# A change to a kernel

A Trainium2 kernel in raw Bass. Each change is traced through the code before it is run; then its result is given, and at the end why.

## The inputs

From the reference program:

~~~python
kernel_name = 'mk_gnn_resnorm_d1_gnn_r8_f50dca'
_drawn_inputs = setup_inputs
def setup_inputs(seed: int=0):
    np.random.seed(seed)
    _w = jnp.asarray
    def _rec_inputs():
        import jax
        import jax.numpy as jnp
        _gk = jax.random.key(seed)
        x = -0.0001006 + 1 * jax.random.normal(jax.random.fold_in(_gk, 1), (6250, 96), jnp.float32)
        src = jax.random.randint(jax.random.fold_in(_gk, 2), (100000,), 0, 6250, jnp.int32)
        dst = jnp.minimum((6250 * jax.random.uniform(jax.random.fold_in(_gk, 3), (100000,)) ** 2.0).astype(jnp.int32), 49999)
        _o = jnp.argsort(dst, stable=True)
        src = src[_o]
        dst = dst[_o]
        edge_attr_96 = 5.93493e-05 + 1.00006 * jax.random.normal(jax.random.fold_in(_gk, 11), (100000, 96), jnp.float32)
        return (x, src, dst, edge_attr_96)
    x, src, dst, edge_attr_96 = _rec_inputs()
    def _L0_gnn_setup():
        import jax, jax.numpy as jnp
        import numpy as np
        N_NODES = 6250
        N_EDGES = 100000
        IN_DIM = 96
        NUM_HEADS = 8
        HEAD_DIM = IN_DIM // NUM_HEADS
        key = jax.random.key(seed)
        ks = jax.random.split(key, 11)
        s = 1.0 / np.sqrt(IN_DIM)
        return {'x': jax.random.normal(ks[0], (N_NODES, IN_DIM), dtype=jnp.float32), 'edge_index': jax.random.randint(ks[1], (2, N_EDGES), 0, N_NODES, dtype=jnp.int64), 'edge_attr': jax.random.normal(ks[2], (N_EDGES, IN_DIM), dtype=jnp.float32), 'Wq': jax.random.normal(ks[3], (IN_DIM, IN_DIM), dtype=jnp.float32) * s, 'bq': jax.random.normal(ks[4], (IN_DIM,), dtype=jnp.float32) * s, 'Wk': jax.random.normal(ks[5], (IN_DIM, IN_DIM), dtype=jnp.float32) * s, 'bk': jax.random.normal(ks[6], (IN_DIM,), dtype=jnp.float32) * s, 'We': jax.random.normal(ks[7], (IN_DIM, IN_DIM), dtype=jnp.float32) * s, 'be': jax.random.normal(ks[8], (IN_DIM,), dtype=jnp.float32) * s, 'Wv': jax.random.normal(ks[9], (IN_DIM, IN_DIM), dtype=jnp.float32) * s, 'bv': jax.random.normal(ks[10], (IN_DIM,), dtype=jnp.float32) * s}
    _L0_gnn_all = _L0_gnn_setup()
    _L0_gnn_in = {k: v for k, v in _L0_gnn_all.items() if k in ('Wq', 'bq', 'Wk', 'bk', 'We', 'be', 'Wv', 'bv')}
    del _L0_gnn_all
    return {'x': x, 'src': src, 'dst': dst, 'edge_attr_96': edge_attr_96, 'L0_gnn_Wq': _L0_gnn_in['Wq'], 'L0_gnn_bq': _L0_gnn_in['bq'], 'L0_gnn_Wk': _L0_gnn_in['Wk'], 'L0_gnn_bk': _L0_gnn_in['bk'], 'L0_gnn_We': _L0_gnn_in['We'], 'L0_gnn_be': _L0_gnn_in['be'], 'L0_gnn_Wv': _L0_gnn_in['Wv'], 'L0_gnn_bv': _L0_gnn_in['bv']}
def setup_inputs(seed=0):
    import zlib
    import numpy as np
    out = dict(_drawn_inputs(seed))
    spreads = {}
    factors = {}
    for name, (base, spread) in spreads.items():
        noise = np.random.default_rng([zlib.crc32(name.encode()), seed]).standard_normal(out[name].shape)
        drawn = base * np.exp(spread * noise) if base else spread * noise
        out[name] = jnp.asarray(drawn.astype(out[name].dtype))
    for name, factor in factors.items():
        out[name] = (out[name] * factor).astype(out[name].dtype)
    return out
~~~

## The kernel

This version passes the check below. Parts that the changes do not touch are left out, as marked.

~~~python
import math
from contextlib import ExitStack
import numpy as np
import concourse.bass as bass
from concourse import mybir
F32 = mybir.dt.float32
BF16 = mybir.dt.bfloat16
I32 = mybir.dt.int32
U32 = mybir.dt.uint32
ALU = mybir.AluOpType
ACT = mybir.ActivationFunctionType
AX_X = mybir.AxisListType.X
P = 128
N_NODES, N_EDGES = 6250, 100000
HEADS, HEAD_DIM = 8, 12
DIM = HEADS * HEAD_DIM
SUMS = DIM + HEADS
EPS_Z, EPS_NORM, CLIP = 1e-6, 1e-5, 5.0
GROUP_TILES = 4
GROUP = GROUP_TILES * P
GROUPS = -(-N_EDGES // GROUP)
TILES = -(-N_EDGES // P)
EDGES_PADDED = GROUPS * GROUP
PAIRS = GROUPS // 2
QUAD = 4
QUADS = GROUPS // QUAD
WINDOW = 80
EARLY = 8
IN_FLIGHT = 8
NODE_TILES = -(-N_NODES // P)
TABLE_TILES = NODE_TILES + 1
TABLE_ROWS = TABLE_TILES * P
STAGE = 10
STAGES = TABLE_TILES // STAGE
RING_TILES, UNITS_IN_RING = 20, 4
UNIT_FIRST = [*(t + u for t in range(0, TABLE_TILES, 10) for u in (0, 6)), TABLE_TILES]
UNITS = len(UNIT_FIRST) - 1
KVQ = 3 * DIM
X_PARTS = 10
X_PARTS_FROM, X_PARTS_EVERY = 16, 4
SPAN = 512
SPANS = -(-(N_NODES + 1) // SPAN)
ACC_NODES = SPANS * SPAN
FINAL_TILES = 4
STEP_NODES = FINAL_TILES * P
LAST_TILES = 3
FIRST_TILES = [*range(0, NODE_TILES - LAST_TILES, FINAL_TILES), NODE_TILES - LAST_TILES, NODE_TILES]
STEPS = len(FIRST_TILES) - 1
FINAL_RING = 3
KV_RING, EA_RING, REL_RING, QWIN_RING, PICK_RING, MSG_RING = 16, 8, 8, 8, 4, 4
QE_RING = 3
GENERAL, WINDOWED, STREAMED = 0, 1, 2
IN_RANGE = "the least of node numbers below N_NODES, and of N_NODES where edges are padded"
FINISHED_AFTER = [math.ceil(N_EDGES / GROUP * math.sqrt(first * P / N_NODES) + 0.4) for first in FIRST_TILES[1:STEPS]]
TURNED, WEIGHED, SUMMED, ADDED = 2, 3, 5, 5
LAG_TRANSPOSE, LAG_DIVIDE, LAG_RSTD, LAG_SHIFT, LAG_NORMALISE = 7, 7, 8, 9, 10
STREAMED_STEPS = sum(after + LAG_NORMALISE < GROUPS + ADDED for after in FINISHED_AFTER)
def tiles_of(group):
    return min(GROUP_TILES, TILES - group * GROUP_TILES)
def edges_in(tile):
    return min(P, N_EDGES - tile * P)
def steps_at(group, lag, streamed):
    return [s for s in range(STREAMED_STEPS) if FINISHED_AFTER[s] + lag == group] if streamed else []
def node_bank(step, streamed):
    return (FINISHED_AFTER[step] if streamed and step < STREAMED_STEPS else step) % 2
def in_drain(step, streamed):
    return streamed and step >= STREAMED_STEPS - 1
def steps_left(streamed):
    return range(STREAMED_STEPS if streamed else 0, STEPS)
def tiles_in(step):
    return FIRST_TILES[step + 1] - FIRST_TILES[step]
def stores_of(step):
    first, n = FIRST_TILES[step], tiles_in(step)
    whole = min(n, N_NODES // P - first)
    return [(0, whole, P)] * (whole > 0) + [(whole, 1, N_NODES % P)] * (whole < n)
def stores_before(step):
    return sum(len(stores_of(s)) for s in range(step % FINAL_RING, step, FINAL_RING))
def build(nc, xT, x_rows, src_cols, dst_cols, dst_rows, eaT, weights, biases, ones, out):
    assert GROUPS % QUAD == 0 and TABLE_TILES % STAGE == 0 and STAGE % 2 == 0
    assert all(UNIT_FIRST[u + UNITS_IN_RING] == UNIT_FIRST[u] + RING_TILES for u in range(UNITS - UNITS_IN_RING))
    assert all(first % 2 == 0 for first in UNIT_FIRST)
    assert N_NODES + WINDOW <= ACC_NODES and N_NODES + P <= TABLE_ROWS + 1
    assert all(FIRST_TILES[step] == min(step * FINAL_TILES, NODE_TILES - LAST_TILES)
               for step in range(STREAMED_STEPS + 1))
    assert X_PARTS_FROM + X_PARTS * X_PARTS_EVERY < FINISHED_AFTER[0]
    assert EA_RING == REL_RING == QWIN_RING and WINDOW <= P
    assert PICK_RING > ADDED - WEIGHED and MSG_RING >= ADDED - TURNED and QE_RING > TURNED
    assert FINISHED_AFTER[STREAMED_STEPS - 2] + LAG_DIVIDE < GROUPS + 1 == FINISHED_AFTER[STREAMED_STEPS - 1] + LAG_DIVIDE
# ... lines 89 to 92 left out
    kv_table = nc.dram_tensor("kv_table", [TABLE_ROWS, 2 * DIM], F32).ap()
    q_table = nc.dram_tensor("q_table", [TABLE_ROWS, DIM], F32).ap()
    rel_rows_dram = nc.dram_tensor("rel_rows_dram", [GROUPS, GROUP], BF16).ap()
    base_dram = nc.dram_tensor("base_dram", [GROUPS], F32).ap()
    span_dram = nc.dram_tensor("span_dram", [GROUPS], F32).ap()
    with ExitStack() as ctx:
        def sb(name, shape, dt):
            return ctx.enter_context(nc.sbuf_tensor(name, shape, dt))
        def two_banks(name):
            return ctx.enter_context(nc.psum_tensor(name, [P, 2, 512], F32))
        def sem(name):
            return ctx.enter_context(nc.semaphore(name))
# ... lines 105 to 107 left out
        neg_part = sb("neg_part", [P, 1], F32)
        ident = sb("ident", [P, P], F32)
        eps_norm = sb("eps_norm", [P, 1], F32)
        x_both = sb("x_both", [P, TABLE_ROWS], F32)
        x_t = x_both[0:DIM + 1, :]
        x_n = x_both[:, 0:TABLE_TILES * DIM].rearrange("p (t d) -> p t d", d=DIM)
        w_all = sb("w_all", [P, 4 * DIM], F32)
        w_kvq, w_kv = w_all[0:DIM + 1, 0:KVQ], w_all[0:DIM + 1, 0:2 * DIM]
        w_q, w_e = w_all[0:DIM + 1, 2 * DIM:KVQ], w_all[:, KVQ:4 * DIM]
        early_t = sb("early_t", [DIM + 1, 2, GROUP], F32)
        node_stage = sb("node_stage", [P, RING_TILES, KVQ], F32)
        stage_row = node_stage[:].rearrange("p t d -> p (t d)")
        result_cols, msg_cols = 2 * FINAL_RING * FINAL_TILES * DIM, MSG_RING * GROUP_TILES * SUMS
        results = stage_row[:, 0:result_cols].rearrange(
# ... lines 122 to 147 left out
        kv = sb("kv", [P, KV_RING, GROUP_TILES, 2 * DIM], F32)
# ... lines 149 to 174 left out
        ps_eq, ps_qe, ps_seg, ps_dve = banks[0:3], banks[3:5], banks[5:7], banks[7]
        ps_early_kv, ps_early_t = banks[0:4], banks[6:8]
        window_iota = ps_dve[:, 0:WINDOW]
        score = ps_dve[:, 2 * P:2 * P + 2 * GROUP_TILES * HEADS].rearrange(
            "p (b t h) -> p b t h", b=2, t=GROUP_TILES)
        weight = ps_dve[:, 3 * P:3 * P + GROUP_TILES * HEADS].rearrange("p (t h) -> p t h", t=GROUP_TILES)
        l_x = [sem(f"l_x{i}") for i in range(STAGES)]
        l_w = sem("l_w")
        l_src_early = sem("l_src_early")
        l_src = sem("l_src")
        l_rows = sem("l_rows")
        l_dst = sem("l_dst")
        l_xn = sem("l_xn")
        c_xones = sem("c_xones")
        c_ones = sem("c_ones")
        c_ones_ea = sem("c_ones_ea")
# ... lines 191 to 204 left out
        x_mm = sem("x_mm")
# ... lines 206 to 212 left out
        e_kv = [sem(f"e_kv{i}") for i in range(IN_FLIGHT)]
# ... lines 214 to 220 left out
        e_kq = sem("e_kq")
        e_copy = sem("e_copy")
        e_qe = sem("e_qe")
        e_turn = sem("e_turn")
# ... lines 225 to 228 left out
        e_msg = sem("e_msg")
# ... lines 230 to 253 left out
        f_y_last = sem("f_y_last")
        f_out = [sem(f"f_out{i}") for i in range(FINAL_RING)]
        def landing_of(group, t):
            return e_kv[(group * GROUP_TILES + t) % IN_FLIGHT]
        def landed(tile):
            return e_kv[tile % IN_FLIGHT], 16 * (tile // IN_FLIGHT + 1)
        def node_sums(step, streamed):
            bank = ps_eq[step - (STREAMED_STEPS - 1)] if in_drain(step, streamed) else ps_seg[node_bank(step, streamed)]
            return bank[:, WINDOW:WINDOW + FINAL_TILES * SUMS]
        early_cols = EARLY * GROUP_TILES
        kv_store = kv_table.rearrange("(t p) d -> p t d", p=P)
        q_store = q_table.rearrange("(t p) d -> p t d", p=P)
        def path_of(eng):
            eng.wait_ge(r_ready, 1)
            return eng.value_load(path_i[0:1, 0:1], min_val=GENERAL, max_val=STREAMED)
        def bases_of(engine, quad):
            return nc.values_load_multi_w_load_instructions(
                base_i[0:1, quad * QUAD:(quad + 1) * QUAD], engines=[engine], min_val=0, max_val=N_NODES,
                skip_runtime_bounds_check_because=IN_RANGE)[1]
        def all_tables_stored(eng):
            for i in range(UNITS_IN_RING):
                eng.wait_ge(d_table[i], 32 * len(range(i, UNITS, UNITS_IN_RING)))
        def by_path(eng, path, windowed, general):
# ... lines 277 to 285 left out
        def _(sp):
# ... lines 287 to 312 left out
            def load_features(group):
                slot = group % EA_RING
                sp.dma_start(ea[0:DIM, slot, :], eaT[:, group * GROUP:(group + 1) * GROUP]).then_inc(e_ea[slot], 16)
# ... lines 316 to 319 left out
            def load_window(group, base):
                sp.dma_start(q_win[0:WINDOW, group % QWIN_RING, :], q_table[bass.ds(base, WINDOW), :]
                             ).then_inc(e_qwin[group % QWIN_RING], 16)
# ... lines 323 to 327 left out
            def store_result(step):
                slot = step % FINAL_RING
                if step < STEPS - 1:
                    sp.wait_ge(f_y, step + 1)
                else:
                    sp.wait_ge(f_y_last, tiles_in(step))
                for tile, n, rows in stores_of(step):
                    first = (FIRST_TILES[step] + tile) * P
                    sp.dma_start(out[first:first + (n - 1) * P + rows, :].rearrange("(t p) d -> p t d", p=rows),
                                 y[0:rows, slot, tile:tile + n, :]).then_inc(f_out[slot], 16)
            def all_stored():
                for slot in range(FINAL_RING):
                    sp.wait_ge(f_out[slot], 16 * sum(len(stores_of(s)) for s in range(slot, STEPS, FINAL_RING)))
            def windowed(streamed):
                all_tables_stored(sp)
                stored = 0
                sp.wait_ge(c_zero, 3)
                for quad in range(QUADS):
                    for group, base in enumerate(bases_of(mybir.EngineType.SP, quad), quad * QUAD):
                        if group >= EA_RING:
                            sp.wait_ge(e_dist, group - REL_RING + 1)
                            load_rows(group)
                            sp.wait_ge(e_q, group - EA_RING + 1)
                            load_features(group)
                        load_window(group, base)
                    while (streamed and stored < STREAMED_STEPS
                           and FINISHED_AFTER[stored] + LAG_NORMALISE < QUAD * (quad - 2)):
                        store_result(stored)
                        stored += 1
                for step in range(stored, STEPS):
                    store_result(step)
                all_stored()
            def general():
                for slot in range(EA_RING):
                    sp.wait_ge(e_ea[slot], 16)
                    sp.wait_ge(e_rel[slot], 16)
                with sp.Fori(0, GROUPS) as group:
                    sp.wait_ge(g_free, group + 1)
                    sp.dma_start(ea[0:DIM, 0, 0:GROUP], eaT[:, bass.ds(group * GROUP, GROUP)]).then_inc(g_ea, 16)
                for step in range(STEPS):
                    store_result(step)
                all_stored()
            by_path(sp, path, windowed, general)
        @block.gpsimd
        def _(pool):
# ... lines 373 to 378 left out
            def gather(rows, table, group, t, semaphore):
                tile = group * GROUP_TILES + t
                n = edges_in(tile)
                pool.indirect_dma_start(rows[0:n, :], None, table,
                                        bass.IndirectOffsetOnAxis(ap=src_idx[0:n, tile:tile + 1], axis=0)
                                        ).then_inc(semaphore, 16)
            def room_for(tile):
                if tile >= IN_FLIGHT:
                    pool.wait_ge(*landed(tile - IN_FLIGHT))
            pool.wait_ge(l_src_early, 16)
            for group in range(EARLY):
                for t in range(GROUP_TILES):
# ... lines 391 to 394 left out
            path = path_of(pool)
            def windowed(streamed):
                for group in range(EARLY, GROUPS):
                    slot = group % KV_RING
                    if group >= KV_RING:
                        pool.wait_ge(e_msg, group - KV_RING + 1)
                    for t in range(tiles_of(group)):
                        room_for(group * GROUP_TILES + t)
                        gather(kv[:, slot, t, :], kv_table, group, t, landing_of(group, t))
            def general():
                pool.wait_ge(l_dst, 16)
                pool.wait_ge(x_kv, 2 * EARLY)
                with pool.Fori(0, GROUPS) as group:
                    pool.wait_ge(g_free, group + 1)
                    cols = bass.ds(group * GROUP_TILES, GROUP_TILES)
                    nc.gpsimd.tensor_copy(g_src[:], src_idx[:, cols]).then_inc(g_idx, 1)
                    nc.gpsimd.tensor_copy(g_dst[:], dst_idx[:, cols]).then_inc(g_idx, 1)
                    pool.wait_ge(g_idx, group * 2 + 2)
                    pool.sem_inc(g_step, 1)
                    for t in range(GROUP_TILES):
                        pool.indirect_dma_start(
                            kv[:, 0, t, :], None, kv_table,
                            bass.IndirectOffsetOnAxis(ap=g_src[:, t:t + 1], axis=0)).then_inc(g_gather, 16)
                        pool.indirect_dma_start(
                            g_q[:, t, :], None, q_table,
                            bass.IndirectOffsetOnAxis(ap=g_dst[:, t:t + 1], axis=0)).then_inc(g_gather, 16)
            by_path(pool, path, windowed, general)
        @block.scalar
        def _(act):
            act.dma_start(rows_i[:], dst_rows).then_inc(l_rows, 16)
            act.dma_start(x_t[DIM:DIM + 1, :], ones[0:1, :]).then_inc(c_xones, 16)
            act.dma_start(dst_idx[:], dst_cols).then_inc(l_dst, 16)
            act.dma_start(early_t[DIM:DIM + 1, :, :], ones[0:1, 0:2 * GROUP]).then_inc(c_ones, 16)
            nc.scalar.preload_act_table_set("natural_log_exp_and_others")
            for pair in range(TABLE_TILES // 2):
                tile = 2 * pair
                if tile in UNIT_FIRST[UNITS_IN_RING:]:
# ... lines 432 to 436 left out
            def early_kv(group):
                for half in range(2):
                    act.wait_ge(x_mm, 2 * group + half + 1)
                    nc.scalar.copy(kv[:, group, 2 * half:2 * half + 2, :],
                                   ps_early_kv[(2 * group + half) % 4][:, 0:4 * DIM].rearrange(
                                       "p (t d) -> p t d", t=2)).then_inc(x_kv, 1)
# ... lines 443 to 445 left out
                early_kv(group)
            act.wait_ge(c_float, 2)
            path = path_of(act)
            def load_x_by_node(part):
                tiles = slice(part * TABLE_TILES // X_PARTS, (part + 1) * TABLE_TILES // X_PARTS)
                act.dma_start(x_n[:, tiles, :], x_rows.rearrange("(t p) d -> p t d", p=P)[:, tiles, :]
                              ).then_inc(l_xn, 16)
            def make_pick_t(group):
                n = tiles_of(group) * P
                slot, b = group % REL_RING, group % 2
                act.wait_ge(e_rel[slot], 16 * (group // REL_RING + 1))
                if group >= 3:
                    act.wait_ge(e_q, group - 2)
                nc.scalar.activation(distance[:, b, 0:n], rel_bc[:, slot, 0:n], ACT.Abs,
                                     bias=neg_part[0:WINDOW, :]).then_inc(e_dist, 1)
                act.wait_ge(e_dist, group + 1)
                nc.scalar.activation(pick_t[0:WINDOW, group % 3, 0:n], distance[:, b, 0:n], ACT.Relu,
                                     bias=1.0, scale=-1.0).then_inc(e_pt, 1)
            def copy_features(group):
                n = tiles_of(group) * P
                act.wait_ge(e_e, group + 1)
                nc.scalar.copy(e_t[:, group % 2, 0:n], ps_eq[2 * group % 3][0:DIM, 0:n]).then_inc(e_copy, 1)
# ... lines 468 to 480 left out
            def normalise(step):
                s, n = step % FINAL_RING, tiles_in(step)
                act.wait_ge(f_shift, step + 1)
                if step >= FINAL_RING:
                    act.wait_ge(f_out[s], 16 * stores_before(step))
                for t in range(n):
                    last = nc.scalar.activation(y[:, s, t, :], h[:, s, t, :], ACT.Identity,
                                                bias=shift[:, s, t:t + 1], scale=rstd[:, s, t:t + 1])
                last.then_inc(f_y, 1)
            def finish_nodes(steps):
                for step in steps:
                    deviations(step)
                    if step < STEPS - 1:
                        normalise(step)
            def windowed(streamed):
                make_pick_t(0)
                for group in range(TURNED + 1):
                    make_pick_t(group + 1)
                    copy_features(group)
                for group in range(GROUPS + ADDED - TURNED):
                    if group + TURNED + 2 < GROUPS:
                        make_pick_t(group + TURNED + 2)
                    if group + TURNED + 1 < GROUPS:
                        copy_features(group + TURNED + 1)
                    if group < GROUPS:
                        exponentials(group)
                    part, between = divmod(group - X_PARTS_FROM, X_PARTS_EVERY)
                    if 0 <= part < X_PARTS and between == 0:
                        load_x_by_node(part)
                    for step in steps_at(group + TURNED, LAG_RSTD, streamed):
                        deviations(step)
                    for step in steps_at(group + TURNED, LAG_NORMALISE, streamed):
                        normalise(step)
                finish_nodes(steps_left(streamed))
            def general():
                for part in range(X_PARTS):
                    load_x_by_node(part)
                with act.Fori(0, GROUPS) as group:
                    act.wait_ge(g_clip, group + 1)
                    nc.scalar.activation(msg[:, 0, :, DIM:SUMS], clipped[:, 0], ACT.Exp).then_inc(g_exp, 1)
                finish_nodes(range(STEPS))
            by_path(act, path, windowed, general)
        @block.vector
        def _(dve):
# ... lines 525 to 595 left out
            def queries_times_features(group):
                n = tiles_of(group) * P
                dve.wait_ge(e_copy, group + 1)
                dve.wait_ge(e_q, group + 1)
                nc.vector.tensor_tensor(qe_t[:, group % QE_RING, 0:n], e_t[:, group % 2, 0:n],
                                        ps_eq[(2 * group + 1) % 3][0:DIM, 0:n], ALU.mult).then_inc(e_qe, 1)
            def times_keys(group):
                n, slot = tiles_of(group), group % KV_RING
                for t in range(n):
                    dve.wait_ge(*landed(group * GROUP_TILES + t))
                if group < EARLY:
                    dve.wait_ge(x_kv, 2 * group + 2)
                dve.wait_ge(e_turn, group + 1)
                nc.vector.tensor_tensor(kq[:, group % 2, 0:n, :], kv[:, slot, 0:n, 0:DIM],
                                        ps_qe[group % 2][:, 0:n * DIM].rearrange("p (t d) -> p t d", t=n),
                                        ALU.mult).then_inc(e_kq, 1)
            def sum_heads(group):
# ... lines 613 to 617 left out
            def clip(group):
                n = tiles_of(group)
                dve.wait_ge(e_sum, group + 1)
                nc.vector.tensor_scalar(clipped[:, group % 2, 0:n, :], score[:, group % 2, 0:n, :],
                                        CLIP, -CLIP, ALU.min, ALU.max).then_inc(e_clip, 1)
# ... lines 623 to 656 left out
                                        z_inv[:, s, 0:n, :].unsqueeze(3).to_broadcast([P, n, HEADS, HEAD_DIM]),
                                        ALU.mult).then_inc(f_div, 1)
            def statistics(step):
                first, n, s = FIRST_TILES[step], tiles_in(step), step % FINAL_RING
                dve.wait_ge(f_div, step + 1)
                nc.vector.tensor_tensor(h[:, s, 0:n, :], h[:, s, 0:n, :], x_n[:, first:first + n, :], ALU.add
                                        ).then_inc(f_hx, 1)
                dve.wait_ge(f_hx, step + 1)
                for t in range(n):
# ... lines 666 to 669 left out
            def divide(step, streamed):
                divisors(step, streamed)
                quotients(step, streamed)
                statistics(step)
# ... lines 674 to 676 left out
            def shifts(step):
                n, s = tiles_in(step), step % FINAL_RING
                dve.wait_ge(f_rstd, step + 1)
                nc.vector.scalar_tensor_tensor(shift[:, s, 0:n], moments[:, s, 0:n, 0], -1.0, rstd[:, s, 0:n],
                                               ALU.mult, ALU.mult).then_inc(f_shift, 1)
# ... lines 682 to 687 left out
                    nc.vector.tensor_scalar(y[:, s, t, :], h[:, s, t, :], moments[:, s, t, 0:1], rstd[:, s, t:t + 1],
                                            ALU.subtract, ALU.mult).then_inc(f_y_last, 1)
            def finish_nodes(steps, streamed):
                dve.wait_ge(l_xn, 16 * X_PARTS)
                for step in steps:
                    divide(step, streamed)
                    if step < STEPS - 1:
                        shifts(step)
                normalise_last()
            def windowed(streamed):
                all_tables_stored(dve)
                for group in range(GROUPS + 1 if streamed else GROUPS + ADDED):
                    if group < GROUPS:
                        queries_times_features(group)
                    if TURNED <= group < GROUPS + TURNED:
                        times_keys(group - TURNED)
                    if WEIGHED <= group < GROUPS + WEIGHED:
                        make_pick(group - WEIGHED)
                    if TURNED <= group < GROUPS + TURNED:
                        sum_heads(group - TURNED)
                    if WEIGHED <= group < GROUPS + WEIGHED:
                        weigh_v(group - WEIGHED)
                    if TURNED <= group < GROUPS + TURNED:
                        clip(group - TURNED)
                    if group >= ADDED:
                        accumulate(group - ADDED)
                    if streamed and group == FINISHED_AFTER[0]:
                        dve.wait_ge(l_xn, 16 * X_PARTS)
                    for step in steps_at(group, LAG_DIVIDE, streamed):
                        divide(step, streamed)
                    for step in steps_at(group, LAG_SHIFT, streamed):
                        shifts(step)
                if streamed:
                    drain()
                else:
                    finish_nodes(steps_left(streamed), streamed)
# ... lines 724 to 744 left out
            def general():
                all_tables_stored(dve)
                dve.wait_ge(x_kv, 2 * EARLY)
                dve.sem_inc(g_free, 1)
                per_group = 6 + SPANS
                with dve.Fori(0, GROUPS) as group:
                    done = [0]
                    def then(instruction):
                        done[0] += 1
                        instruction.then_inc(g_chain, 1)
                        dve.wait_ge(g_chain, group * per_group + done[0])
                    cols = bass.ds(group * GROUP_TILES, GROUP_TILES)
                    then(nc.vector.tensor_copy(g_dst_f[:], dst_f[:, cols]))
                    dve.wait_ge(g_gather, group * (32 * GROUP_TILES) + 32 * GROUP_TILES)
                    then(nc.vector.tensor_tensor(kq[:, 0], g_q[:], kv[:, 0, :, 0:DIM], ALU.mult))
                    dve.wait_ge(g_e, group + 1)
                    then(nc.vector.tensor_tensor(kq[:, 1], kq[:, 0], ps_eq[0][:, 0:GROUP_TILES * DIM].rearrange(
                        "p (t d) -> p t d", t=GROUP_TILES), ALU.mult))
                    then(nc.vector.tensor_reduce(score[:, 0], heads(kq[:, 1]), axis=AX_X, op=ALU.add))
                    then(nc.vector.tensor_scalar(clipped[:, 0], score[:, 0], CLIP, -CLIP, ALU.min, ALU.max))
                    dve.sem_inc(g_clip, 1)
                    dve.wait_ge(g_exp, group + 1)
                    m = msg[:, 0]
                    then(nc.vector.tensor_tensor(
                        heads(m[:, :, 0:DIM]), heads(kv[:, 0, :, DIM:2 * DIM]),
                        m[:, :, DIM:SUMS].unsqueeze(3).to_broadcast([P, GROUP_TILES, HEADS, HEAD_DIM]), ALU.mult))
                    for span in range(SPANS):
                        for t in range(GROUP_TILES):
                            last = nc.vector.tensor_scalar(g_pick[:, t, :], iota[:], float(span * SPAN),
                                                           g_dst_f[:, t:t + 1], ALU.add, ALU.is_equal)
                        last.then_inc(g_pk, 1)
                        dve.wait_ge(g_seg, group * SPANS + (span + 1))
                        nodes = acc_t[:, span * SPAN:(span + 1) * SPAN]
                        then(nc.vector.tensor_tensor(nodes, nodes, ps_seg[0][0:SUMS, :], ALU.add))
                    dve.sem_inc(g_free, 1)
                dve.sem_inc(g_acc, 1)
                finish_nodes(range(STEPS), False)
            by_path(dve, path, windowed, general)
        @block.tensor
        def _(pe):
# ... lines 785 to 838 left out
                    pe.wait_ge(e_copy, group)
                nc.tensor.matmul(ps_eq[(2 * group + 1) % 3][0:DIM, 0:n], q_win[:, slot, :], pick_t[:, group % 3, 0:n],
                                 start=True, stop=True).then_inc(e_q, 1)
            def turn(group):
                if group + TURNED >= GROUPS:
                    pe.wait_ge(e_qe, group + 1)
                if group >= 2:
                    pe.wait_ge(e_kq, group - 1)
                for t in range(tiles_of(group)):
                    last = nc.tensor.transpose(ps_qe[group % 2][:, t * DIM:(t + 1) * DIM],
                                               qe_t[:, group % QE_RING, t * P:(t + 1) * P], ident[0:DIM, 0:DIM])
                last.then_inc(e_turn, 1)
            def segment_sums(group, streamed):
                n = tiles_of(group)
                pe.wait_ge(e_msg, group + 1)
# ... lines 854 to 874 left out
            def windowed(streamed):
                for group in range(GROUPS + SUMMED):
                    if group < GROUPS:
                        features_and_queries(group)
                    if TURNED <= group < GROUPS + TURNED:
                        turn(group - TURNED)
                    for step in steps_at(group, LAG_TRANSPOSE, streamed):
                        pe.wait_ge(e_acc, FINISHED_AFTER[step] + 1)
                        sums_by_node(step, streamed)
                    if group >= SUMMED:
                        segment_sums(group - SUMMED, streamed)
                pe.wait_ge(e_acc, GROUPS)
                sums_left(steps_left(streamed), streamed)
            def general():
                with pe.Fori(0, GROUPS) as group:
                    pe.wait_ge(g_ea, group * 16 + 16)
                    for t in range(GROUP_TILES):
                        last = nc.tensor.matmul(ps_eq[0][:, t * DIM:(t + 1) * DIM], ea[:, 0, t * P:(t + 1) * P],
                                                w_e, start=True, stop=True)
                    last.then_inc(g_e, 1)
                    for span in range(SPANS):
                        pe.wait_ge(g_pk, group * SPANS + (span + 1))
                        for t in range(GROUP_TILES):
                            last = nc.tensor.matmul(ps_seg[0][0:SUMS, :], msg[:, 0, t, :], g_pick[:, t, :],
                                                    start=(t == 0), stop=(t == GROUP_TILES - 1))
                        last.then_inc(g_seg, 1)
                pe.wait_ge(g_acc, 1)
                sums_left(range(STEPS), False)
            by_path(pe, path, windowed, general)
def kernel(x, src, dst, edge_attr_96, L0_gnn_Wq, L0_gnn_bq, L0_gnn_Wk, L0_gnn_bk, L0_gnn_We, L0_gnn_be,
# ... lines 905 to 908 left out
    x_rows = np.zeros((TABLE_ROWS, DIM), x.dtype)
# ... lines 910 to 912 left out
    src_padded = np.zeros(EDGES_PADDED, src.dtype)
# ... lines 914 to 916 left out
    arrays = {
        "x_t_in": np.ascontiguousarray(x_rows.T),
        "x_rows_in": x_rows,
        "src_cols_in": np.ascontiguousarray(src_padded.reshape(-1, P).T).view(np.uint32),
        "dst_cols_in": np.ascontiguousarray(dst_padded.reshape(-1, P).T).view(np.uint32),
        "dst_rows_in": dst_padded.reshape(PAIRS, 2, GROUP),
        "ea_t_in": ea_t,
    }
# ... lines 925 to 928 left out
    ap = {n: nc.dram_tensor(n, a.shape, mybir.dt.from_np(a.dtype), kind="ExternalInput").ap()
          for n, a in arrays.items()}
    out = nc.dram_tensor("out", [N_NODES, DIM], F32, kind="ExternalOutput").ap()
    build(nc, ap["x_t_in"], ap["x_rows_in"], ap["src_cols_in"], ap["dst_cols_in"], ap["dst_rows_in"],
          ap["ea_t_in"], ap["weights_in"], ap["biases_in"], ap["ones_in"], out)
    r = run_bass_kernel_spmd(nc, [arrays], core_ids=[0])
    return r.results[0]["out"]
~~~

## The check

Each version is built for the chip and then run in the instruction-level simulator with its race detector on. The run must end, and the outputs must be finite and agree with the reference within bounds. A version can fail by a data race, a semaphore race, a deadlock, NaN or inf, wrong values, a read of memory that it has not written, or a refusal by the build. The simulator fills memory that was never written with NaN and refuses most reads of bytes that still belong to an earlier tile.

## Change 1, to the kernel above

~~~diff
--- before.py
+++ after.py
@@ -36,8 +36,6 @@
 UNIT_FIRST = [*(t + u for t in range(0, TABLE_TILES, 10) for u in (0, 6)), TABLE_TILES]
 UNITS = len(UNIT_FIRST) - 1
 KVQ = 3 * DIM
-X_PARTS = 10
-X_PARTS_FROM, X_PARTS_EVERY = 16, 4
 SPAN = 512
 SPANS = -(-(N_NODES + 1) // SPAN)
 ACC_NODES = SPANS * SPAN
@@ -50,6 +48,12 @@
 KV_RING, EA_RING, REL_RING, QWIN_RING, PICK_RING, MSG_RING = 16, 8, 8, 8, 4, 4
 QE_RING = 3
 GENERAL, WINDOWED, STREAMED = 0, 1, 2
+COLS_ACT, COLS_DVE = 8, 8
+LOCALS, LOCAL_FIRST, LOCAL_SETTLE, LOCAL_LEAD = 5, 8, 6, 8
+LOCAL_ROUNDS = GROUP // (COLS_ACT + COLS_DVE)
+PRODUCTS_AT = [LOCAL_FIRST + (i + 1) * LOCAL_ROUNDS + LOCAL_SETTLE for i in range(LOCALS)]
+LOCAL = [at + LOCAL_LEAD for at in PRODUCTS_AT]
+NODES = "sources are node numbers below N_NODES"
 IN_RANGE = "the least of node numbers below N_NODES, and of N_NODES where edges are padded"
 FINISHED_AFTER = [math.ceil(N_EDGES / GROUP * math.sqrt(first * P / N_NODES) + 0.4) for first in FIRST_TILES[1:STEPS]]
 TURNED, WEIGHED, SUMMED, ADDED = 2, 3, 5, 5
@@ -57,6 +61,13 @@
 STREAMED_STEPS = sum(after + LAG_NORMALISE < GROUPS + ADDED for after in FINISHED_AFTER)
 def tiles_of(group):
     return min(GROUP_TILES, TILES - group * GROUP_TILES)
+def gathered_before(group):
+    return GROUP_TILES * (group - sum(g < group for g in LOCAL))
+def local_round(group):
+    local, round_ = divmod(group - LOCAL_FIRST, LOCAL_ROUNDS)
+    return (local, round_) if 0 <= local < LOCALS else (None, None)
+def product_at(group):
+    return [(i, group - at) for i, at in enumerate(PRODUCTS_AT) if 0 <= group - at < GROUP_TILES]
 def edges_in(tile):
     return min(P, N_EDGES - tile * P)
 def steps_at(group, lag, streamed):
@@ -75,14 +86,16 @@
     return [(0, whole, P)] * (whole > 0) + [(whole, 1, N_NODES % P)] * (whole < n)
 def stores_before(step):
     return sum(len(stores_of(s)) for s in range(step % FINAL_RING, step, FINAL_RING))
-def build(nc, xT, x_rows, src_cols, dst_cols, dst_rows, eaT, weights, biases, ones, out):
+def build(nc, xT, x_rows, src_cols, src_local, dst_cols, dst_rows, eaT, weights, biases, ones, out):
     assert GROUPS % QUAD == 0 and TABLE_TILES % STAGE == 0 and STAGE % 2 == 0
     assert all(UNIT_FIRST[u + UNITS_IN_RING] == UNIT_FIRST[u] + RING_TILES for u in range(UNITS - UNITS_IN_RING))
     assert all(first % 2 == 0 for first in UNIT_FIRST)
     assert N_NODES + WINDOW <= ACC_NODES and N_NODES + P <= TABLE_ROWS + 1
     assert all(FIRST_TILES[step] == min(step * FINAL_TILES, NODE_TILES - LAST_TILES)
                for step in range(STREAMED_STEPS + 1))
-    assert X_PARTS_FROM + X_PARTS * X_PARTS_EVERY < FINISHED_AFTER[0]
+    assert LOCALS * (COLS_ACT + COLS_DVE) * LOCAL_ROUNDS == LOCALS * GROUP and EARLY <= LOCAL_FIRST
+    assert LOCAL_SETTLE >= TURNED + 2 and max(LOCAL) < GROUPS - 1 and min(LOCAL) >= KV_RING
+    assert LOCAL_LEAD + ADDED < KV_RING and LOCAL_LEAD > GROUP_TILES and LOCAL_SETTLE + GROUP_TILES < LOCAL_ROUNDS
     assert EA_RING == REL_RING == QWIN_RING and WINDOW <= P
     assert PICK_RING > ADDED - WEIGHED and MSG_RING >= ADDED - TURNED and QE_RING > TURNED
     assert FINISHED_AFTER[STREAMED_STEPS - 2] + LAG_DIVIDE < GROUPS + 1 == FINISHED_AFTER[STREAMED_STEPS - 1] + LAG_DIVIDE
@@ -108,13 +121,12 @@
         neg_part = sb("neg_part", [P, 1], F32)
         ident = sb("ident", [P, P], F32)
         eps_norm = sb("eps_norm", [P, 1], F32)
-        x_both = sb("x_both", [P, TABLE_ROWS], F32)
-        x_t = x_both[0:DIM + 1, :]
-        x_n = x_both[:, 0:TABLE_TILES * DIM].rearrange("p (t d) -> p t d", d=DIM)
+        x_t = sb("x_t", [DIM + 1, TABLE_ROWS], F32)
         w_all = sb("w_all", [P, 4 * DIM], F32)
         w_kvq, w_kv = w_all[0:DIM + 1, 0:KVQ], w_all[0:DIM + 1, 0:2 * DIM]
         w_q, w_e = w_all[0:DIM + 1, 2 * DIM:KVQ], w_all[:, KVQ:4 * DIM]
         early_t = sb("early_t", [DIM + 1, 2, GROUP], F32)
+        src_row = sb("src_row", [LOCALS, GROUP], I32)
         node_stage = sb("node_stage", [P, RING_TILES, KVQ], F32)
         stage_row = node_stage[:].rearrange("p t d -> p (t d)")
         result_cols, msg_cols = 2 * FINAL_RING * FINAL_TILES * DIM, MSG_RING * GROUP_TILES * SUMS
@@ -178,13 +190,19 @@
         score = ps_dve[:, 2 * P:2 * P + 2 * GROUP_TILES * HEADS].rearrange(
             "p (b t h) -> p b t h", b=2, t=GROUP_TILES)
         weight = ps_dve[:, 3 * P:3 * P + GROUP_TILES * HEADS].rearrange("p (t h) -> p t h", t=GROUP_TILES)
+        ps_local_k, ps_local_v = ps_qe[0][:, GROUP_TILES * DIM:][:, 0:DIM], ps_qe[1][:, GROUP_TILES * DIM:][:, 0:DIM]
         l_x = [sem(f"l_x{i}") for i in range(STAGES)]
         l_w = sem("l_w")
         l_src_early = sem("l_src_early")
         l_src = sem("l_src")
         l_rows = sem("l_rows")
         l_dst = sem("l_dst")
-        l_xn = sem("l_xn")
+        l_xn = [sem(f"l_xn{i}") for i in range(FINAL_RING)]
+        l_src_row = sem("l_src_row")
+        c_cols_act = sem("c_cols_act")
+        c_cols_dve = sem("c_cols_dve")
+        n_mm = sem("n_mm")
+        n_kv = sem("n_kv")
         c_xones = sem("c_xones")
         c_ones = sem("c_ones")
         c_ones_ea = sem("c_ones_ea")
@@ -254,9 +272,9 @@
         f_y_last = sem("f_y_last")
         f_out = [sem(f"f_out{i}") for i in range(FINAL_RING)]
         def landing_of(group, t):
-            return e_kv[(group * GROUP_TILES + t) % IN_FLIGHT]
-        def landed(tile):
-            return e_kv[tile % IN_FLIGHT], 16 * (tile // IN_FLIGHT + 1)
+            return e_kv[(gathered_before(group) + t) % IN_FLIGHT]
+        def landed(gathered):
+            return e_kv[gathered % IN_FLIGHT], 16 * (gathered // IN_FLIGHT + 1)
         def node_sums(step, streamed):
             bank = ps_eq[step - (STREAMED_STEPS - 1)] if in_drain(step, streamed) else ps_seg[node_bank(step, streamed)]
             return bank[:, WINDOW:WINDOW + FINAL_TILES * SUMS]
@@ -270,6 +288,10 @@
             return nc.values_load_multi_w_load_instructions(
                 base_i[0:1, quad * QUAD:(quad + 1) * QUAD], engines=[engine], min_val=0, max_val=N_NODES,
                 skip_runtime_bounds_check_because=IN_RANGE)[1]
+        def columns_of(engine, local, first, n):
+            return nc.values_load_multi_w_load_instructions(
+                src_row[local:local + 1, first:first + n], engines=[engine], min_val=0, max_val=N_NODES - 1,
+                skip_runtime_bounds_check_because=NODES)[1]
         def all_tables_stored(eng):
             for i in range(UNITS_IN_RING):
                 eng.wait_ge(d_table[i], 32 * len(range(i, UNITS, UNITS_IN_RING)))
@@ -335,12 +357,18 @@
                     first = (FIRST_TILES[step] + tile) * P
                     sp.dma_start(out[first:first + (n - 1) * P + rows, :].rearrange("(t p) d -> p t d", p=rows),
                                  y[0:rows, slot, tile:tile + n, :]).then_inc(f_out[slot], 16)
+            def load_x(step):
+                slot, first, n = step % FINAL_RING, FIRST_TILES[step], tiles_in(step)
+                if step >= FINAL_RING:
+                    sp.wait_ge(f_out[slot], 16 * stores_before(step))
+                sp.dma_start(y[:, slot, 0:n, :], x_rows.rearrange("(t p) d -> p t d", p=P)[:, first:first + n, :]
+                             ).then_inc(l_xn[slot], 16)
             def all_stored():
                 for slot in range(FINAL_RING):
                     sp.wait_ge(f_out[slot], 16 * sum(len(stores_of(s)) for s in range(slot, STEPS, FINAL_RING)))
             def windowed(streamed):
                 all_tables_stored(sp)
-                stored = 0
+                stored, loaded = 0, 0
                 sp.wait_ge(c_zero, 3)
                 for quad in range(QUADS):
                     for group, base in enumerate(bases_of(mybir.EngineType.SP, quad), quad * QUAD):
@@ -350,14 +378,22 @@
                             sp.wait_ge(e_q, group - EA_RING + 1)
                             load_features(group)
                         load_window(group, base)
+                    while quad >= 2 and loaded < min(stored + FINAL_RING, STEPS):
+                        load_x(loaded)
+                        loaded += 1
                     while (streamed and stored < STREAMED_STEPS
                            and FINISHED_AFTER[stored] + LAG_NORMALISE < QUAD * (quad - 2)):
                         store_result(stored)
                         stored += 1
                 for step in range(stored, STEPS):
                     store_result(step)
+                    if step + FINAL_RING in range(loaded, STEPS):
+                        load_x(step + FINAL_RING)
                 all_stored()
             def general():
+                all_tables_stored(sp)
+                for step in range(FINAL_RING):
+                    load_x(step)
                 for slot in range(EA_RING):
                     sp.wait_ge(e_ea[slot], 16)
                     sp.wait_ge(e_rel[slot], 16)
@@ -366,6 +402,8 @@
                     sp.dma_start(ea[0:DIM, 0, 0:GROUP], eaT[:, bass.ds(group * GROUP, GROUP)]).then_inc(g_ea, 16)
                 for step in range(STEPS):
                     store_result(step)
+                    if step + FINAL_RING < STEPS:
+                        load_x(step + FINAL_RING)
                 all_stored()
             by_path(sp, path, windowed, general)
         @block.gpsimd
@@ -382,9 +420,9 @@
                 pool.indirect_dma_start(rows[0:n, :], None, table,
                                         bass.IndirectOffsetOnAxis(ap=src_idx[0:n, tile:tile + 1], axis=0)
                                         ).then_inc(semaphore, 16)
-            def room_for(tile):
-                if tile >= IN_FLIGHT:
-                    pool.wait_ge(*landed(tile - IN_FLIGHT))
+            def room_for(gathered):
+                if gathered >= IN_FLIGHT:
+                    pool.wait_ge(*landed(gathered - IN_FLIGHT))
             pool.wait_ge(l_src_early, 16)
             for group in range(EARLY):
                 for t in range(GROUP_TILES):
@@ -395,11 +433,13 @@
             path = path_of(pool)
             def windowed(streamed):
                 for group in range(EARLY, GROUPS):
+                    if group in LOCAL:
+                        continue
                     slot = group % KV_RING
                     if group >= KV_RING:
                         pool.wait_ge(e_msg, group - KV_RING + 1)
                     for t in range(tiles_of(group)):
-                        room_for(group * GROUP_TILES + t)
+                        room_for(gathered_before(group) + t)
                         gather(kv[:, slot, t, :], kv_table, group, t, landing_of(group, t))
             def general():
                 pool.wait_ge(l_dst, 16)
@@ -425,6 +465,7 @@
             act.dma_start(x_t[DIM:DIM + 1, :], ones[0:1, :]).then_inc(c_xones, 16)
             act.dma_start(dst_idx[:], dst_cols).then_inc(l_dst, 16)
             act.dma_start(early_t[DIM:DIM + 1, :, :], ones[0:1, 0:2 * GROUP]).then_inc(c_ones, 16)
+            act.dma_start(src_row[:], src_local).then_inc(l_src_row, 16)
             nc.scalar.preload_act_table_set("natural_log_exp_and_others")
             for pair in range(TABLE_TILES // 2):
                 tile = 2 * pair
@@ -446,10 +487,23 @@
                 early_kv(group)
             act.wait_ge(c_float, 2)
             path = path_of(act)
-            def load_x_by_node(part):
-                tiles = slice(part * TABLE_TILES // X_PARTS, (part + 1) * TABLE_TILES // X_PARTS)
-                act.dma_start(x_n[:, tiles, :], x_rows.rearrange("(t p) d -> p t d", p=P)[:, tiles, :]
-                              ).then_inc(l_xn, 16)
+            def copy_columns(group):
+                local, round_ = local_round(group)
+                if local is None:
+                    return
+                if local >= 2 and round_ == 0:
+                    act.wait_ge(n_mm, GROUP_TILES * (local - 1))
+                first = round_ * COLS_ACT
+                for i, node in enumerate(columns_of(mybir.EngineType.Activation, local, first, COLS_ACT)):
+                    last = nc.scalar.copy(early_t[:, local % 2, first + i:first + i + 1], x_t[:, bass.ds(node, 1)])
+                last.then_inc(c_cols_act, 1)
+            def local_kv(local, t):
+                slot = LOCAL[local] % KV_RING
+                if t == 0:
+                    act.wait_ge(e_msg, LOCAL[local] - KV_RING + 1)
+                act.wait_ge(n_mm, GROUP_TILES * local + t + 1)
+                nc.scalar.copy(kv[:, slot, t, 0:DIM], ps_local_k)
+                nc.scalar.copy(kv[:, slot, t, DIM:2 * DIM], ps_local_v).then_inc(n_kv, 1)
             def make_pick_t(group):
                 n = tiles_of(group) * P
                 slot, b = group % REL_RING, group % 2
@@ -493,6 +547,7 @@
                     if step < STEPS - 1:
                         normalise(step)
             def windowed(streamed):
+                act.wait_ge(l_src_row, 16)
                 make_pick_t(0)
                 for group in range(TURNED + 1):
                     make_pick_t(group + 1)
@@ -504,17 +559,15 @@
                         copy_features(group + TURNED + 1)
                     if group < GROUPS:
                         exponentials(group)
-                    part, between = divmod(group - X_PARTS_FROM, X_PARTS_EVERY)
-                    if 0 <= part < X_PARTS and between == 0:
-                        load_x_by_node(part)
+                    for local, t in product_at(group + TURNED):
+                        local_kv(local, t)
+                    copy_columns(group)
                     for step in steps_at(group + TURNED, LAG_RSTD, streamed):
                         deviations(step)
                     for step in steps_at(group + TURNED, LAG_NORMALISE, streamed):
                         normalise(step)
                 finish_nodes(steps_left(streamed))
             def general():
-                for part in range(X_PARTS):
-                    load_x_by_node(part)
                 with act.Fori(0, GROUPS) as group:
                     act.wait_ge(g_clip, group + 1)
                     nc.scalar.activation(msg[:, 0, :, DIM:SUMS], clipped[:, 0], ACT.Exp).then_inc(g_exp, 1)
@@ -601,8 +654,11 @@
                                         ps_eq[(2 * group + 1) % 3][0:DIM, 0:n], ALU.mult).then_inc(e_qe, 1)
             def times_keys(group):
                 n, slot = tiles_of(group), group % KV_RING
-                for t in range(n):
-                    dve.wait_ge(*landed(group * GROUP_TILES + t))
+                if group in LOCAL:
+                    dve.wait_ge(n_kv, GROUP_TILES * (LOCAL.index(group) + 1))
+                else:
+                    for t in range(n):
+                        dve.wait_ge(*landed(gathered_before(group) + t))
                 if group < EARLY:
                     dve.wait_ge(x_kv, 2 * group + 2)
                 dve.wait_ge(e_turn, group + 1)
@@ -657,9 +713,10 @@
                                         z_inv[:, s, 0:n, :].unsqueeze(3).to_broadcast([P, n, HEADS, HEAD_DIM]),
                                         ALU.mult).then_inc(f_div, 1)
             def statistics(step):
-                first, n, s = FIRST_TILES[step], tiles_in(step), step % FINAL_RING
+                n, s = tiles_in(step), step % FINAL_RING
+                dve.wait_ge(l_xn[s], 16 * (step // FINAL_RING + 1))
                 dve.wait_ge(f_div, step + 1)
-                nc.vector.tensor_tensor(h[:, s, 0:n, :], h[:, s, 0:n, :], x_n[:, first:first + n, :], ALU.add
+                nc.vector.tensor_tensor(h[:, s, 0:n, :], h[:, s, 0:n, :], y[:, s, 0:n, :], ALU.add
                                         ).then_inc(f_hx, 1)
                 dve.wait_ge(f_hx, step + 1)
                 for t in range(n):
@@ -688,14 +745,26 @@
                     nc.vector.tensor_scalar(y[:, s, t, :], h[:, s, t, :], moments[:, s, t, 0:1], rstd[:, s, t:t + 1],
                                             ALU.subtract, ALU.mult).then_inc(f_y_last, 1)
             def finish_nodes(steps, streamed):
-                dve.wait_ge(l_xn, 16 * X_PARTS)
                 for step in steps:
                     divide(step, streamed)
                     if step < STEPS - 1:
                         shifts(step)
                 normalise_last()
+            def copy_columns(group):
+                local, round_ = local_round(group)
+                if local is None:
+                    return
+                if local >= 2 and round_ == 0:
+                    dve.wait_ge(n_mm, GROUP_TILES * (local - 1))
+                first = LOCAL_ROUNDS * COLS_ACT + round_ * COLS_DVE
+                for i, node in enumerate(columns_of(mybir.EngineType.DVE, local, first, COLS_DVE)):
+                    last = nc.vector.tensor_copy(early_t[:, local % 2, first + i:first + i + 1],
+                                                 x_t[:, bass.ds(node, 1)])
+                last.then_inc(c_cols_dve, 1)
             def windowed(streamed):
                 all_tables_stored(dve)
+                dve.wait_ge(x_mm, 2 * EARLY)
+                dve.wait_ge(l_src_row, 16)
                 for group in range(GROUPS + 1 if streamed else GROUPS + ADDED):
                     if group < GROUPS:
                         queries_times_features(group)
@@ -711,8 +780,7 @@
                         clip(group - TURNED)
                     if group >= ADDED:
                         accumulate(group - ADDED)
-                    if streamed and group == FINISHED_AFTER[0]:
-                        dve.wait_ge(l_xn, 16 * X_PARTS)
+                    copy_columns(group)
                     for step in steps_at(group, LAG_DIVIDE, streamed):
                         divide(step, streamed)
                     for step in steps_at(group, LAG_SHIFT, streamed):
@@ -839,6 +907,16 @@
                     pe.wait_ge(e_copy, group)
                 nc.tensor.matmul(ps_eq[(2 * group + 1) % 3][0:DIM, 0:n], q_win[:, slot, :], pick_t[:, group % 3, 0:n],
                                  start=True, stop=True).then_inc(e_q, 1)
+            def local_products(local, t):
+                if t == 0:
+                    pe.wait_ge(c_cols_act, LOCAL_ROUNDS * (local + 1))
+                    pe.wait_ge(c_cols_dve, LOCAL_ROUNDS * (local + 1))
+                if GROUP_TILES * local + t:
+                    pe.wait_ge(n_kv, GROUP_TILES * local + t)
+                columns = early_t[:, local % 2, t * P:(t + 1) * P]
+                nc.tensor.matmul(ps_local_k, columns, w_all[0:DIM + 1, 0:DIM], start=True, stop=True)
+                nc.tensor.matmul(ps_local_v, columns, w_all[0:DIM + 1, DIM:2 * DIM], start=True, stop=True
+                                 ).then_inc(n_mm, 1)
             def turn(group):
                 if group + TURNED >= GROUPS:
                     pe.wait_ge(e_qe, group + 1)
@@ -883,6 +961,8 @@
                         sums_by_node(step, streamed)
                     if group >= SUMMED:
                         segment_sums(group - SUMMED, streamed)
+                    for local, t in product_at(group):
+                        local_products(local, t)
                 pe.wait_ge(e_acc, GROUPS)
                 sums_left(steps_left(streamed), streamed)
             def general():
@@ -918,6 +998,7 @@
         "x_t_in": np.ascontiguousarray(x_rows.T),
         "x_rows_in": x_rows,
         "src_cols_in": np.ascontiguousarray(src_padded.reshape(-1, P).T).view(np.uint32),
+        "src_local_in": np.ascontiguousarray(src_padded.reshape(GROUPS, GROUP)[LOCAL]),
         "dst_cols_in": np.ascontiguousarray(dst_padded.reshape(-1, P).T).view(np.uint32),
         "dst_rows_in": dst_padded.reshape(PAIRS, 2, GROUP),
         "ea_t_in": ea_t,
@@ -929,7 +1010,7 @@
     ap = {n: nc.dram_tensor(n, a.shape, mybir.dt.from_np(a.dtype), kind="ExternalInput").ap()
           for n, a in arrays.items()}
     out = nc.dram_tensor("out", [N_NODES, DIM], F32, kind="ExternalOutput").ap()
-    build(nc, ap["x_t_in"], ap["x_rows_in"], ap["src_cols_in"], ap["dst_cols_in"], ap["dst_rows_in"],
+    build(nc, ap["x_t_in"], ap["x_rows_in"], ap["src_cols_in"], ap["src_local_in"], ap["dst_cols_in"], ap["dst_rows_in"],
           ap["ea_t_in"], ap["weights_in"], ap["biases_in"], ap["ones_in"], out)
     r = run_bass_kernel_spmd(nc, [arrays], core_ids=[0])
     return r.results[0]["out"]
~~~

### Trace

1. Hunks in order.
- Constants: `X_PARTS*` removed. New `LOCALS`, `LOCAL_ROUNDS`, `PRODUCTS_AT`, `LOCAL`, with helpers `gathered_before`, `local_round`, `product_at`.
- `build` gains `src_local`. `x_both` becomes `x_t`; `x_n` is gone; `src_row` is new.
- PSUM: `ps_local_k` and `ps_local_v` are placed in `ps_qe[0]` and `ps_qe[1]`, from column 384.
- Semaphores: `l_xn` becomes a list of 3; `l_src_row`, `c_cols_act`, `c_cols_dve`, `n_mm`, `n_kv` are new.
- `landing_of`, `landed`, `room_for`: gather numbering skips local groups.
- SP: `load_x` puts x rows into `y`. Pool skips local groups.
- ACT: `src_row` load, `copy_columns`, `local_kv`. DVE: `copy_columns`, new waits in `times_keys`, `y` read in `statistics`.
- PE: `local_products` at the end of each `windowed` iteration. Host: `src_local_in`.

2. Numbers. GROUPS = 196, TILES = 782, LOCAL_ROUNDS = 512/16 = 32. `PRODUCTS_AT` = 46, 78, 110, 142, 174 and `LOCAL` = 54, 86, 118, 150, 182, all in kv slot 6. The asserts hold: 5·16·32 = 2560, 6 ≥ 4, 182 < 195, 54 ≥ 16, 13 < 16, 10 < 32.

3. Gather numbering. Group 53 holds gathers 212..215; group 55 starts at `gathered_before(55)` = 4·54 = 216, so the sequence has no hole. Group 195 has 2 tiles. The producer uses `landing_of` and the consumer `landed(gathered_before(group) + t)`, on the same index. Slot 6 of group 54 is written by ACT after `act.wait_ge(e_msg, LOCAL[local] - KV_RING + 1)` = 39, which covers group 38; group 70's gather waits `e_msg` ≥ 55. Closed.

4. Columns. ACT fills `early_t` columns 0..255 and DVE 256..511, each 8 per round for 32 rounds, at iterations 8..39 for local 0. All 97 rows come from `x_t`, so the ones row comes too. Could early products still read `early_t`? ACT's `early_kv` waits on `x_mm`, and DVE waits `x_mm` 2·EARLY. Local 2 reuses buffer 0 after `n_mm` ≥ 4, which local 0's four products give. `src_row` is int32 from `src_local_in`, waited for by `l_src_row` on both engines. The values are those of `src_padded` rows 54, 86, 118, 150 and 182. The products use w columns 0:96 and 96:192, the K and V halves; the shapes are [97,128] and [97,96] into [128,96]. Values agree with the table rows.

5. Deadlock? PE iteration 46 waits for ACT iteration 39, which needs features up to group 42 and clip(39), made at DVE iteration 41. PE iteration 47, t = 1, waits `n_kv` ≥ 1, from ACT iteration 44; that needs `copy_features(47)`, whose matmul is at the head of PE iteration 47. ACT iteration 45 then needs group 48's features before `local_kv(0,1)`, and PE reaches iteration 48 after its t = 1 product. At t = 3 ACT iteration 47 ends with `n_kv` = 4, and `times_keys(54)` at DVE iteration 56 waits for 4. No cycle.

6. x through `y`. `load_x` comes after `all_tables_stored(sp)`, so the staged table bytes below `results` are finished. Steps 0..2 load at quad 2. Step 0 has FINISHED_AFTER 57, so it stores at quad 19 (67 < 68); step 3 loads at quad 20, well before its divide at 120. Step 8 stores at quad 47 and step 11 loads at quad 48; the tail stores step 9 and loads step 12. `load_x` waits `f_out`, and `statistics` waits `l_xn[s]` at 16·(step//3+1). `normalise` overwrites `y` after `f_shift`, which DVE issues after that read. No gap appears in the printed lines.

7. Space: `x_t` keeps the 25,600 bytes per partition of `x_both`; `src_row` adds 2,048. The growth is small and the full total is not formable from the printed lines. Columns 384..479 stay inside one 512-word bank. fp32 matmul output is legal, and no accumulation in `ps_qe` is broken, since `turn` transposes without adding.

8. PSUM banks. The question: does anything keep the new accesses apart from `turn` and `times_keys`, which use columns 0..383 of the same two banks? At PE iteration 46, `turn(44)` writes `ps_qe[0]` and raises `e_turn` to 45. PE then runs `segment_sums(41, ...)` and `local_products(0, 0)`. That waits `c_cols_act` and `c_cols_dve` at 32, reached at iteration 39 of those engines, and has no `n_kv` wait because 4·0+0 is 0. The matmul writes `ps_local_k`, in bank `ps_qe[0]`.
Meanwhile DVE's `times_keys(44)`, at its iteration 46, waits `e_turn` ≥ 45 and reads `ps_qe[0][:, 0:n * DIM]`. Its increment, `e_kq` = 45, is awaited by `turn(46)` at PE iteration 48, not by `local_products`. The printed wait in `segment_sums(41)` is `e_msg` ≥ 42, made by DVE at iteration 44. Neither follows `times_keys(44)`.

9. The other bank: `ps_local_v` is in `ps_qe[1]`, holding `turn(43)`, read by `times_keys(43)` at DVE iteration 45. PE at iteration 46 knows `e_kq` ≥ 43 from `turn(44)`, so group 42 only. This pair is unordered too, in the printed lines.

10. ACT's side. `local_kv(0, 0)` runs at ACT iteration 44 after `exponentials(44)`, and reads both banks. PE iteration 47 has `turn(45)` writing `ps_qe[1]` before its `n_kv` wait; `turn` itself waits only `e_kq` ≥ 44. So PE may write that bank while ACT copies out `ps_local_v`. DVE's `times_keys(45)` reads the same bank with no relation to `n_kv`. The same happens at t = 1..3 and for every local.

11. Does disjointness of columns excuse this? The Trainium skill, in its PSUM page, says TensorE, ScalarE and VectorE may not be in one bank and 32-partition quadrant at the same time, disjoint columns included; it raises a collision and readers get wrong data. All these accesses cover 128 partitions, so no quadrant separates them. `n_mm` and `n_kv` order the new columns, but not the pairs of steps 8 to 10. `segment_sums`, `features_and_queries` and `exponentials` are partly left out; their hidden waits cannot be read.

12. Forecast. Steps 3 to 7 show no fault in the printed lines. The fault ranked first is step 8: from PE iteration 46 a matmul writes `ps_qe[0]` while DVE's read of that bank, released by the `turn` of the same iteration, is unordered with it. Step 10's ACT read against `turn` follows. Columns are disjoint, so a check by bytes alone would let both through and leave right values; a check by bank reports a conflict. The forecast is a data race by PSUM bank.

Verdict before the run: it fails with a data race (chance of passing: 30 in 100).

### Result

The version failed with a data race.

~~~text
PsumBankConflict: PSUM bank conflict (core 0): DVE READ(ps_qe_seg) and the earlier PE WRITE(ps_qe_seg) both use PSUM bank 4, partitions 0-31, and nothing orders them: the earlier instruction is PE instruction #558 and engine DVE is only synchronized with PE instructions through #542.
Prior Instruction I-64545 :  PE Matmult out=[dt.float32@ps_qe_seg_set+384:[[1024, 128], [1, 96]]] in=[dt.float32@w_all_set+96:[[384, 97], [1, 96]], dt.float32@early_t_set:[[1024, 97], [1, 128]]] start_tensor_calc=True stop_tensor_calc=True tile_size=(128, 128) tile_position=(0, 0)  update:S[n_mm]++1
Current Instruction I-37182 : DVE TensorTensor wait:S[e_turn]>=44 out=[dt.float32@kq_set+384:[[768, 128], [1, 384]]] in=[dt.float32@kv_set+8448:[[12288, 128], [192, 4], [1, 96]], dt.float32@ps_qe_seg_set:[[1024, 128], [1, 384]]] op=AluOpType.mult  update:S[e_kq]++1
~~~

## Trying a fix

Step 9 found it: PE's write at `+384` in bank 4 is `ps_local_v` in `ps_qe[1]`; DVE's read, on `e_turn` 44, is `times_keys(43)`. The products need an `e_kq` wait; step 10's twin needs `n_kv` before the next `turn`, since no bank is free.

~~~diff
--- before.py
+++ after.py
@@ -912,6 +912,5 @@
                     pe.wait_ge(c_cols_act, LOCAL_ROUNDS * (local + 1))
                     pe.wait_ge(c_cols_dve, LOCAL_ROUNDS * (local + 1))
-                if GROUP_TILES * local + t:
-                    pe.wait_ge(n_kv, GROUP_TILES * local + t)
+                pe.wait_ge(e_kq, PRODUCTS_AT[local] + t - TURNED + 1)
                 columns = early_t[:, local % 2, t * P:(t + 1) * P]
                 nc.tensor.matmul(ps_local_k, columns, w_all[0:DIM + 1, 0:DIM], start=True, stop=True)
@@ -956,4 +955,6 @@
                         features_and_queries(group)
                     if TURNED <= group < GROUPS + TURNED:
+                        for local, t in product_at(group - 1):
+                            pe.wait_ge(n_kv, GROUP_TILES * local + t + 1)
                         turn(group - TURNED)
                     for step in steps_at(group, LAG_TRANSPOSE, streamed):
~~~

At iteration 46 PE waits `e_kq` 45, so both banks are read before the products; at 47 it waits `n_kv` 1 before `turn(45)`, so ACT has copied both before DVE's next read. The risk is deadlock: `local_kv(0, 0)` follows `copy_features(47)`, but the new wait stands after `features_and_queries(47)`, and `times_keys(44)` needs only `turn(44)`. No cycle appears in the printed lines; left-out waits and a second hidden fault remain possible. Chance of passing: 80 in 100.

The patched version passed the check.

The pass confirms that the two waits together remove the reported conflict and bring no deadlock in the simulator; neither was tested alone, and the patched version was not run on a chip. It cures the fault, giving up the overlap of the products with `times_keys` and of the next `turn` with ACT's copies. "needs only `turn(44)`" is false: `times_keys(44)` also waits `landed`, and DVE runs `queries_times_features(46)` before it.

## Why change 1 failed

The Trainium skill's PSUM page gives the rule: two engines in one bank and quadrant at once collide, disjoint columns included. Before the change, the windowed loop's printed lines shared these banks between `turn` and `times_keys` alone, kept apart by `e_turn` and `e_kq`. On a chip an overlap raises `PSUM_COLLISION` and can corrupt reads, so harm is real whenever timing makes the accesses meet (not run).

The trace in hindsight. Step 9 names the exact pair, bank and missing order; step 11 supplies the rule. Step 12 misranks: "The fault ranked first is step 8" (`ps_qe[0]`, `times_keys(44)`), whereas the run stopped at step 9's pair, which DVE reaches one iteration earlier. Step 8's pair is unordered in the printed lines too; the run stopped before it could be reported, and the patch's `e_kq` wait orders it. The result settles that the check judges by bank, the doubt left in step 12, and that no hidden wait ordered this pair, left open in step 11. Step 10's second fault, the ACT read against `turn(45)`, was not reported by itself; the patched version closes it with the `n_kv` wait before `turn`.

To carry over. When new matmul output goes into spare columns of a PSUM bank already in use on the same 32-partition quadrants, check that its write and its evacuation sit inside the wait chain for the whole bank in those quadrants, against every other engine that touches it there, since disjoint columns do not separate them.
